# A change to a kernel

A Trainium2 kernel in raw Bass. Each change is traced through the code before it is run; then its result is given, and at the end why.

## The inputs

From the reference program:

~~~python
kernel_name = 'mk_metaformer_d1_conv_nchw512_582b3a'
~~~

The reference program's inputs, by name, type and shape:

~~~text
x: float32 [8, 512, 64, 64]
L0_conv_bias: float32 [512]
L0_conv_up_filter: float32 [12]
L0_conv_down_filter: float32 [12]
L0_ffn_gate_w: float32 [64, 512]
L0_ffn_gate_b: float32 [64]
L0_ffn_w1: float32 [64, 512, 256]
L0_ffn_w3: float32 [64, 512, 256]
L0_ffn_w2: float32 [64, 256, 512]
~~~

## The kernel

This version passes the check below. Parts that the changes do not touch are left out, as marked.

~~~python
import numpy as np
import concourse.bass as bass
import concourse.mybir as mybir
F32 = mybir.dt.float32
F16 = mybir.dt.float16
ALU = mybir.AluOpType
ACT = mybir.ActivationFunctionType
AX = mybir.AxisListType
P = 128
H = W = 64
UP = 138
MAIN = 128
REM = UP - MAIN
REMP = 16
VW = MAIN + REMP
TAPS = 12
TAIL = 5
CG = 8
JG = CG // 2
# ... lines 20 to 25 stand in the diff
def conv_phase(nc, x, bias, bias_cols, consts, out, scratch=()):
    from contextlib import ExitStack
    NI, C = x.shape[0], x.shape[1]
    G = C // CG
    NG = NI * G
    PAIRS = C // 2
    RING = 2 * PAIRS
# ... lines 33 to 38 stand in the diff
        def ps(name, shape):
            return ctx.enter_context(nc.psum_tensor(name, shape, F32))
        def sem(name):
            return ctx.enter_context(nc.semaphore(name))
        cw = {}
        shapes = {k: v.shape[1] for k, v in consts.items()}
        at = dict(zip(shapes, np.cumsum([0] + list(shapes.values())).tolist()))
        stage = sb("c_stage", [P, sum(shapes.values())])
        scaled = sb("c_scaled", [P, max(shapes.values())])
        for k, n in shapes.items():
            cw[k] = [sb(f"c_{k}_{q}", [P, n], F16) for q in ("hi", "lo")]
        up1 = [t[:, 0:2 * VW] for t in cw["up_rows"]]
# ... lines 51 to 56 left out
        corner_mask = cw["corner_mask"][0][:]
        ones_rows = cw["bias_ones"][0][:]
        pick_rows = cw["bias_pick"][0][:]
        bias_row = sb("bias_row", [P, C], F16)
        bias_col = sb("bias_col", [P, G], F16)
        b_row = sb("b_row", [P, C])
        b_col = sb("b_col", [P, G])
# ... lines 64 to 84 stand in the diff
        v_ps = ps("v_ps", [P, 2, 512])
        z_ps = ps("z_ps", [P, 3, 512])
        w_ps = ps("w_ps", [P, 512])
        r_ps = ps("r_ps", [P, 512])
# ... lines 89 to 138 stand in the diff
        block = ctx.enter_context(nc.Block())
        @block.sync
# ... lines 141 to 147 stand in the diff
                    sp.sem_inc(s_pass, 1)
                wait(sp, s_ld[s], (m - s) * 8)
# ... lines 150 to 164 stand in the diff
                    sp.dma_start(out_v[bass.ds(k * JG, JG)].rearrange("a p w -> p a w"),
                                 ob[:, u % 2]).then_inc(s_st[u % 2], 16)
            for m in range(AHEAD):
# ... lines 168 to 175 stand in the diff
                    for s in range(2):
                        load(i * 2 + s + AHEAD, s, False)
                        stores(i * 2 + s)
            if LOADS > 2 * LPI:
                with sp.Fori(fresh // 2, (LOADS - AHEAD) // 2) as i:
                    for s in range(2):
                        load(i * 2 + s + AHEAD, s, True)
                        stores(i * 2 + s)
            with sp.Fori(max(0, LOADS - AHEAD), LOADS) as c:
                stores(c)
# ... lines 186 to 245 stand in the diff
            for k, t in consts.items():
                act.dma_start(stage[:, at[k]:at[k] + shapes[k]], t).then_inc(s_const, 16)
            act.wait_ge(s_zero, 2)
# ... lines 249 to 314 stand in the diff
                dve.tensor_scalar(scaled[:, 0:n], stage[:, at[k]:at[k] + n], scale.get(k, 1.0), None, ALU.mult).then_inc(s_cv, 1)
                dve.wait_ge(s_cv, 3 * i + 1)
                dve.tensor_copy(cw[k][0][:], scaled[:, 0:n]).then_inc(s_cv, 1)
                dve.wait_ge(s_cv, 3 * i + 2)
                if k == "average":
                    dve.tensor_copy(average[:], scaled[:, 0:n]).then_inc(s_cv, 1)
                else:
                    dve.tensor_tensor(cw[k][1][:], scaled[:, 0:n], cw[k][0][:], ALU.subtract).then_inc(s_cv, 1)
                dve.wait_ge(s_cv, 3 * i + 3)
            n = 3 * len(shapes)
            dve.wait_ge(s_bias, 64)
            for src, dst in ((b_row, bias_row), (b_col, bias_col)):
                dve.tensor_scalar(src[:], src[:], -(2.0 ** 0.5), None, ALU.mult).then_inc(s_cv, 1)
                dve.wait_ge(s_cv, n + 1)
                dve.tensor_copy(dst[:], src[:]).then_inc(s_cv, 1)
# ... lines 330 to 355 stand in the diff
                dve.tensor_copy(st[:, 0:1, :], mom[:, 0:1, :]).then_inc(s_momr, 1)
                dve.tensor_tensor(mom[:, 0, :], mom[:, 0, :], mom[:, 0, :], ALU.mult).then_inc(s_momr, 1)
                dve.wait_ge(s_momr, 4 * n + 3)
                dve.tensor_tensor(mom[:, 1, :], mom[:, 1, :], mom[:, 0, :], ALU.subtract).then_inc(s_momr, 1)
                dve.wait_ge(s_momr, 4 * n + 4)
# ... lines 361 to 411 stand in the diff
            def mm(dst, a, b, first=False):
                return pe.matmul(dst, a, b, start=first, stop=False, skip_group_check=True)
            def split(dst, a, b, first=False):
                mm(dst, a[0], b[0], first)
# ... lines 416 to 431 stand in the diff
                              start=True, stop=False, skip_group_check=True)
                    for i in range(nmain):
                        ch = 3 * c + i
                        jp, jj, cp = ch // 4, ch // 2 % 2, ch % 2
                        m = split(z_ps[:, c, i * UP:(i + 1) * UP], [t[:, s, cp * MAIN:(cp + 1) * MAIN, jp] for t in VD],
                                  [t[:, jj, :] for t in up2])
                    if c == 2:
                        mm(z_ps[:, c, 2 * UP:3 * UP], pick_rows,
                           bias_col[:, bass.ds(g % G, 1)].broadcast_to([P, UP]))
                        for jj in range(2):
# ... lines 442 to 452 stand in the diff
                split(w_ps[:].rearrange("p (c h) -> p c h", c=CG)[:, :, H - TAIL:H],
                      [t[:, s, CG, 0:MAIN] for t in ZD], dn3r)
                split(r_ps[0:CG * REM, 0:H], [t[:, s].rearrange("p c r -> p (c r)") for t in ZT], dn3, True)
                split(r_ps[0:CG * REM, H - TAIL:H],
                      [t[:, s].rearrange("p c r -> p (c r)") for t in ZC], dn3c).then_inc(s_wmm, 1)
            def cols_down(g, s):
                pe.wait_ge(s_wl, 2 * g + 2)
                wait(pe, s_ob, g)
                for j in range(JG):
                    split(o_ps[:, j * W:(j + 1) * W], [t[:, s, 2 * j * H:(2 * j + 2) * H] for t in WD], dn4, j == 0)
                ov = o_ps[:, 0:JG * W].rearrange("p (j w) -> p j w", j=JG)
                for cp in range(2):
                    m = split(ov[64 * cp:64 * cp + 64, :, W - TAIL:W], [t[:, s, :] for t in RD],
# ... lines 466 to 481 stand in the diff
            pe.wait_ge(s_cv, 3 * len(shapes) + 6)
            over_groups(pe, lead, boundary)
def conv_layouts(up, down):
    u = np.zeros((UP, H), up.dtype)
    for t in range(TAPS):
        for h in range(H):
            u[2 * h + t, h] = up[t]
    d = np.zeros((H, UP), down.dtype)
# ... lines 490 to 494 left out
    a = np.zeros((2, H, 2 * VW), up.dtype)
    b = np.zeros((2, W, 2, UP), up.dtype)
    for q in range(2):
        a[q, :, q * MAIN:(q + 1) * MAIN] = ut[:, :MAIN]
        a[q, :, 2 * MAIN + q * REMP:2 * MAIN + q * REMP + REM] = ut[:, MAIN:]
# ... lines 500 to 502 left out
    c["down_main"] = dt[:MAIN].copy()
# ... lines 504 to 507 left out
    pick = np.zeros((P, 2, 2, REMP, 2), np.float32)
    for jj in range(2):
        for jp in range(2):
            for cp in range(2):
                ch = 4 * jp + 2 * jj + cp
                blk[jj, cp, :REM, jp, ch] = dt[MAIN:, H - TAIL:]
                cor[jj, cp, :REM, jp] = dt[MAIN:, H - TAIL:]
                mask[jj, cp, :, jp, ch] = 1
                pick[ch, jj, cp, :, jp] = 1
                pick[32 + ch, jj, cp, :, jp] = 1
    c["down_tail_block"] = blk.reshape(P, -1)
    c["down_tail_corner"] = cor.reshape(P, -1)
    cols = np.zeros((P, 2, JG, TAIL), down.dtype)
    for ch in range(CG):
        cols[ch * REM:(ch + 1) * REM, ch % 2, ch // 2] = dt[MAIN:, H - TAIL:]
    c["down_tail_cols"] = cols.reshape(P, -1)
    c["corner_mask"] = mask.reshape(P, -1)
    c["bias_pick"] = pick.reshape(P, -1)
    ones = np.zeros((P, P), np.float32)
    ones[0] = ones[32] = 1
    c["bias_ones"] = ones
    return c
# ... lines 530 to 536 stand in the diff
GROUPS, PICK_GROUPS, TOPK = 8, 4, 8
ROUTE_SCALE = 2.5
WSCALE = 64.0
CAP = 1024
# ... lines 541 to 543 left out
class Steps:
    def __init__(self, eng, sem):
        self.eng, self.sem, self.j, self.base = eng, sem, 0, 0
# ... lines 547 to 552 left out
    def sync(self, settle=False):
        self.eng.wait_ge(self.sem, self.base + self.j)
        if settle:
            self.eng.sem_inc(self.passed, 1)
    def end(self):
        assert self.j == self.per, (self.j, self.per)
# ... lines 559 to 566 left out
def route_phase(nc, out, gate_wt, gate_b, consts, xtok, xrows, slots, flags, executed):
    from contextlib import ExitStack
    U32, I32 = mybir.dt.uint32, mybir.dt.int32
    NI, C = out.shape[0], out.shape[1]
# ... lines 571 to 573 left out
    E = gate_wt.shape[1]
# ... lines 575 to 579 left out
    with ExitStack() as ctx:
        def sb(name, shape, dt=F32):
            return ctx.enter_context(nc.sbuf_tensor("r_" + name, shape, dt))
        def ps(name, shape):
            return ctx.enter_context(nc.psum_tensor("r_" + name, shape, F32))
        def sem(name):
            return ctx.enter_context(nc.semaphore("r_" + name))
        xs = sb("xs", [P, 2, KC, TOK])
        xt = sb("xt", [P, 2, TB, C])
        xn = sb("xn", [P, TB, C])
# ... lines 590 to 604 left out
        pos, over, slot = (sb(n, [P, TB, E]) for n in ("pos", "over", "slot"))
# ... lines 606 to 622 left out
        s_xt, s_sd, s_xh, s_sg = sem("xt_copied"), sem("std"), sem("x_hi"), sem("scores")
        s_flag, s_pass = sem("flag_set"), sem("pass")
# ... lines 625 to 643 left out
        def batches(eng, body):
            eng.wait_ge(s_prep, 7)
            for b in range(2):
                body(b, b)
                wait(eng, s_flag, b)
            def pair(i):
                for s in range(2):
                    b = i * 2 + s
                    go = eng.value_load(flags[0:1, bass.ds(b, 1)], min_val=0, max_val=1)
                    with eng.If(go):
                        body(b, s)
                        eng.wait_ge(s_flag, b)
                        eng.sem_inc(s_pass, 1)
            over_pairs(eng, flags, NI, BPI, pair)
        @block.vector
        def _(dve):
# ... lines 660 to 669 left out
            dve.tensor_scalar(limit[:], first_slot, float(CAP), None, ALU.add).then_inc(s_prep, 1)
# ... lines 671 to 675 left out
            def body(b, s):
# ... lines 677 to 691 left out
                wait(dve, s_xh, b)
                for i in range(TB):
                    at["xn"] = d.did(dve.tensor_scalar(xn[:, i], xt[:, s, i], mv[:, i, 0:1], rstd[:, i:i + 1],
                                                       ALU.subtract, ALU.mult))
# ... lines 696 to 700 left out
                dve.wait_ge(s_xh, b + 1)
# ... lines 702 to 762 left out
                dve.tensor_scalar(executed[:], executed[:], 1.0, None, ALU.add).then_inc(s_ii, 1)
                wait(dve, s_flag, b)
                dve.sem_inc(s_pass, 1)
# ... lines 766 to 779 left out
                if not isinstance(b, int):
                    before = dve.value_load(issued[0:1, s:s + 1], min_val=16, max_val=NB * 16 * TB * TOPK)
                    dve.wait_ge(s_sc[s], before)
                    dve.sem_inc(s_pass, 1)
                    dve.wait_ge(s_ranks, b - 1)
                    dve.sem_inc(s_pass, 1)
# ... lines 786 to 797 left out
        def _(sp):
            sp.dma_start(gw[:], gate_wt.rearrange("(k p) e -> p k e", p=P)).then_inc(s_in, 16)
            sp.dma_start(gb[:], gate_b.rearrange("(a e) -> a e", a=1).broadcast_to([P, E])).then_inc(s_in, 16)
# ... lines 801 to 808 left out
            def body(b, s):
                wait(sp, s_t, b)
                if not isinstance(b, int):
                    sp.sem_inc(s_pass, 1)
# ... lines 813 to 821 left out
        def _(pool):
            pool.wait_ge(s_init, 16)
            def body(b, s):
                pool.wait_ge(s_dd, b * DSTEPS + at["done"])
                pool.sem_inc(s_pass, 1)
# ... lines 827 to 833 left out
                pool.sem_inc(s_ranks, 1)
            batches(pool, body)
        @block.scalar
        def _(act):
            def body(b, s):
                act.wait_ge(s_t, b + 1)
                wait(act, s_stx[s], (b - s) * 8)
                act.activation(xt[:, s], t_ps[:], ACT.Copy).then_inc(s_xt, 1)
                act.wait_ge(s_dd, b * DSTEPS + at["ve"])
                act.activation(sd[:], ve[:], ACT.Sqrt).then_inc(s_sd, 1)
                act.wait_ge(s_dd, b * DSTEPS + at["xn"])
                wait(act, s_str[s], (b - s) * 8)
                act.activation(hi_part(s), xn[:], ACT.Copy).then_inc(s_xh, 1)
# ... lines 847 to 889 left out
        def _(sp):
# ... lines 891 to 895 left out
            sp.sem_inc(s_pass, 1)
        @block2.gpsimd
        def _(pool):
            for s in range(2):
                n = pool.value_load(issued[0:1, s:s + 1], min_val=16, max_val=NB * 16 * TB * TOPK)
                pool.wait_ge(s_sc[s], n)
                pool.sem_inc(s_pass, 1)
def route_consts(T, E):
    p = np.arange(P)
    before = (p[:, None] < p[None, :]).astype(np.float32)
# ... lines 906 to 908 left out
        before, np.ones((P, P), np.float32), np.eye(P, dtype=np.float32),
# ... lines 910 to 912 left out
def expert_phase(nc, w1, w3, w2, ident, slots, xrows, xtok):
    from contextlib import ExitStack
    U32 = mybir.dt.uint32
    E, C, M = w1.shape
    KC, MC = C // P, M // P
# ... lines 918 to 923 left out
    with ExitStack() as ctx:
        def sb(name, shape, dt=F32):
            return ctx.enter_context(nc.sbuf_tensor("e_" + name, shape, dt))
        def ps(name, shape):
            return ctx.enter_context(nc.psum_tensor("e_" + name, shape, F32))
        def sem(name):
            return ctx.enter_context(nc.semaphore("e_" + name))
# ... lines 931 to 937 left out
        xt = [sb(f"xt_{q}", [P, 2, KC, CAP], F16) for q in ("hi", "lo")]
        wf = [sb(f"{n}_f", [P, KC, M]) for n in ("w1", "w3")] + [sb("w2_f", [P, MC, C])]
        wh = [[sb(f"{n}_{q}", [P, 2, C * M // P], F16) for q in ("hi", "lo")] for n in ("w1", "w3", "w2")]
        silu = sb("silu", [P, 2, HALF])
        hf = sb("h", [P, 2, HALF])
        h16 = [sb(f"h_{q}", [P, 2, MC, CAP], F16) for q in ("hi", "lo")]
# ... lines 944 to 954 left out
        s_ymm, s_ye, s_yo, s_pass = sem("y_mm"), sem("y_even"), sem("y_odd"), sem("pass")
# ... lines 956 to 967 left out
        def _(sp):
# ... lines 969 to 978 left out
            def step(e, s):
# ... lines 980 to 983 left out
        def _(pool):
            def gather(e, s):
# ... lines 986 to 993 left out
                pool.sem_inc(s_pass, 1)
# ... lines 995 to 1001 left out
            def step(e, s):
# ... lines 1003 to 1009 left out
                for t in range(NT):
                    pool.wait_ge((s_ye, s_yo)[t % 2], e * (NT // 2) + t // 2 + 1)
                    pool.sem_inc(s_pass, 1)
                    pool.indirect_dma_start(xtok, bass.IndirectOffsetOnAxis(ap=scatter_ids[:, s, t:t + 1], axis=0),
                                            yb[:, s, t], None, compute_op=ALU.add).then_inc(s_sc[s], 16)
# ... lines 1015 to 1018 left out
        def _(act):
            def w_hi(e, s, j):
# ... lines 1021 to 1026 left out
                act.activation(wh[j][0][:, s], wf[j][:].rearrange("p k m -> p (k m)"), ACT.Copy,
                               scale=WSCALE).then_inc(s_whi, 1)
            def x_hi(e, s, n):
# ... lines 1030 to 1032 left out
                act.activation(xt[0][:, s, n % KC, n // KC * HALF:(n // KC + 1) * HALF], x_ps[:, 0],
                               ACT.Copy).then_inc(s_xhi, 1)
            def step(e, s):
                o = 1 - s
                for u in range(UNITS):
                    act.wait_ge(s_hmm, e * (2 * UNITS) + 2 * u + 1)
                    wait(act, s_hf, e * UNITS + u - 1)
                    act.activation(silu[:, u % 2], h_ps[:, u % 2, 0], ACT.Silu, scale=1 / WSCALE).then_inc(s_silu, 1)
# ... lines 1041 to 1045 left out
                    act.activation(h16[0][:, s, u % MC, u // MC * HALF:(u // MC + 1) * HALF], hf[:, u % 2],
                                   ACT.Copy).then_inc(s_hhi, 1)
# ... lines 1048 to 1051 left out
                for t in range(0, NT, 2):
                    act.wait_ge(s_ymm, e * NT + t + 1)
                    act.activation(yb[:, s, t], y_ps[:, 0], ACT.Copy, scale=wcol[:, s, t:t + 1]).then_inc(s_ye, 1)
# ... lines 1055 to 1060 left out
        def _(dve):
            def w_lo(e, s, j):
                dve.wait_ge(s_whi, 3 * e + j + 1)
                dve.scalar_tensor_tensor(out=wh[j][1][:, s], in0=wf[j][:].rearrange("p k m -> p (k m)"),
                                         scalar=WSCALE, in1=wh[j][0][:, s], op0=ALU.mult,
                                         op1=ALU.subtract).then_inc(s_wlo, 1)
# ... lines 1067 to 1071 left out
            def weight_col(e, s):
# ... lines 1073 to 1076 left out
                dve.tensor_copy(wcol[:, s].unsqueeze(2), rows[:, s, :, bass.ds(e + C, 1)]).then_inc(s_wc, 1)
            def step(e, s):
# ... lines 1079 to 1081 left out
                for u in range(UNITS):
# ... lines 1083 to 1087 left out
                    dve.scalar_tensor_tensor(out=hf[:, u % 2], in0=h_ps[:, u % 2, 1], scalar=1 / WSCALE,
                                             in1=silu[:, u % 2], op0=ALU.mult, op1=ALU.mult).then_inc(s_hf, 1)
# ... lines 1090 to 1093 left out
                    dve.tensor_tensor(h16[1][:, s, u % MC, half], hf[:, u % 2], h16[0][:, s, u % MC, half],
                                      ALU.subtract).then_inc(s_hlo, 1)
# ... lines 1096 to 1099 left out
                for t in range(1, NT, 2):
                    dve.wait_ge(s_ymm, e * NT + t + 1)
                    dve.tensor_scalar(yb[:, s, t], y_ps[:, 1], wcol[:, s, t:t + 1], None, ALU.mult).then_inc(s_yo, 1)
# ... lines 1103 to 1111 left out
        def _(pe):
# ... lines 1113 to 1123 left out
            def products(e, s, u, j):
                wait(pe, s_hf, e * UNITS + u - 1)
                half = slice(u // MC * HALF, (u // MC + 1) * HALF)
                for k in range(KC):
                    for a, b in ((0, 0), (0, 1), (1, 0)):
                        col = k * M + u % MC * P
# ... lines 1130 to 1132 left out
            def step(e, s):
# ... lines 1134 to 1159 left out
def finish_phase(nc, ident, xtok, flags, executed, out):
    from contextlib import ExitStack
    C = out.shape[1]
# ... lines 1163 to 1167 left out
    with ExitStack() as ctx:
        def sem(name):
            return ctx.enter_context(nc.semaphore("f_" + name))
# ... lines 1171 to 1177 left out
        s_st, s_pass = [sem("stored0"), sem("stored1")], sem("pass")
# ... lines 1179 to 1193 left out
        def _(sp):
            sp.dma_start(ident_f[:], ident).then_inc(s_in, 16)
            def body(i, b, s):
                wait(sp, s_t[s], i)
                sp.sem_inc(s_pass, 1)
# ... lines 1199 to 1202 left out
        def _(pool):
            def body(i, b, s):
                pool.wait_ge(s_hi[s], i + 1)
                pool.wait_ge(s_lo[s], i + 1)
                pool.dma_start(pixels(b), chan[:, s]).then_inc(s_st[s], 16)
# ... lines 1208 to 1221 left out
        def _(act):
            def body(i, b, s):
                act.wait_ge(s_t[s], i + 1)
                wait(act, s_st[s], i * 16)
                act.activation(chan[:, s, 0:KC // 2], t_ps[:, s, 0:KC // 2], ACT.Copy).then_inc(s_hi[s], 1)
            batches(act, body)
        @block.vector
        def _(dve):
            def body(i, b, s):
                dve.wait_ge(s_t[s], i + 1)
                wait(dve, s_st[s], i * 16)
# ... lines 1233 to 1237 left out
        def _(sp):
            n = sp.value_load(executed[:], min_val=2, max_val=NB)
            for s in range(2):
                sp.wait_ge(s_st[s], ((n + 1 - s) // 2) * 16)
            sp.sem_inc(s_pass, 1)
def metaformer(nc, x, bias, bias_cols, gate_wt, gate_b, w1, w3, w2, moe_consts, *rest):
    out = rest[-1]
    consts = dict(zip(CONV_CONSTS, rest[:-1]))
    NI, C = x.shape[0], x.shape[1]
    E = w1.shape[0]
# ... lines 1248 to 1261 left out
def kernel(x, L0_conv_bias, L0_conv_up_filter, L0_conv_down_filter, L0_ffn_gate_w, L0_ffn_gate_b,
# ... lines 1263 to 1266 left out
    C = x.shape[1]
    T = x.shape[0] * x.shape[2] * x.shape[3]
    E = L0_ffn_gate_w.shape[0]
# ... lines 1270 to 1283 left out
~~~

## The check

Each version is built for the chip and then run in the instruction-level simulator with its race detector on. The run must end, and the outputs must be finite and agree with the reference within bounds. A version can fail by a data race, a semaphore race, a deadlock, NaN or inf, wrong values, a read of memory that it has not written, or a refusal by the build. The simulator fills memory that was never written with NaN and refuses most reads of bytes that still belong to an earlier tile.

## Change 1, to the kernel above

~~~diff
--- before.py
+++ after.py
@@ -20,6 +20,8 @@
 LN_EPS = 1e-6
 CLAMP = 256.0
 FILL = 2
+SPAN = 32
+PART = SPAN * JG // 2
 def wait(eng, sem, value):
     if not (isinstance(value, int) and value <= 0):
         eng.wait_ge(sem, value)
@@ -33,6 +35,7 @@
     x_v = x.rearrange("n (j q) h w -> (n j) (q h) w", q=2)
     out_v = out.rearrange("n (j q) h w -> (n j) (q h) w", q=2)
     CH = 4
+    NCH = G // SPAN
     with ExitStack() as ctx:
         def sb(name, shape, dt=F32):
             return ctx.enter_context(nc.sbuf_tensor(name, shape, dt))
@@ -64,21 +67,24 @@
         average = sb("average", [P, P])
         zeros = sb("zeros", [P, FILL * 576])
         ring = sb("x_ring", [P, RING, W])
-        acc_x = sb("acc_x", [P, JG, W])
-        acc_sq = sb("acc_sq", [P, JG, W])
+        parts = sb("parts", [P, NCH, W, 6])
+        means2 = sb("means2", [P, NCH, W, 2])
         sums = sb("sums", [P, 2, W])
         mom = sb("moments", [P, 2, W])
         std = sb("std", [P, W])
         stats = sb("stats", [P, 2, 2, W])
-        sq = sb("sq", [P, 2, JG, W])
-        xn = sb("xn", [P, 2, JG, W])
-        XD = [sb(f"x16_{q}", [P, 2, JG, W], F16) for q in ("hi", "lo")]
+        xc = sb("x_less_mean", [P, 2 * JG, W])
+        xn = sb("xn", [P, 2, 2 * JG, W])
+        XD = [sb(f"x16_{q}", [P, 2, 2 * JG, W], F16) for q in ("hi", "lo")]
         VD = [sb(f"v16_{q}", [P, 2, 2 * VW, 2], F16) for q in ("hi", "lo")]
         zr = sb("z_relu", [P, 3, 3 * UP])
         zk = sb("z_leaky", [P, 2, 9 * UP])
-        ZD = [sb(f"z16_{q}", [P, 2, 9, UP], F16) for q in ("hi", "lo")]
-        ZT = [sb(f"zt16_{q}", [P, 2, CG, REM], F16) for q in ("hi", "lo")]
-        ZC = [sb(f"zc16_{q}", [P, 2, CG, REM], F16) for q in ("hi", "lo")]
+        Z16 = sb("z16", [P, 2, 2, 9, UP], F16)
+        ZD = [Z16[:, :, q] for q in range(2)]
+        ZT16 = sb("zt16", [P, 2, 2, CG, REM], F16)
+        ZT = [ZT16[:, :, q] for q in range(2)]
+        ZC16 = sb("zc16", [P, 2, 2, CG, REM], F16)
+        ZC = [ZC16[:, :, q] for q in range(2)]
         WD = [sb(f"w16_{q}", [P, 2, CG * H], F16) for q in ("hi", "lo")]
         RD = [sb(f"r16_{q}", [CG * REM, 2, H], F16) for q in ("hi", "lo")]
         ob = sb("out_sb", [P, 2, JG, W])
@@ -89,50 +95,46 @@
         o_ps = ps("o_ps", [P, 512])
         s_const, s_cv, s_bias = sem("const_loaded"), sem("const_split"), sem("bias_split")
         s_zero, s_ld = sem("zeroed"), [sem("x_loaded_even"), sem("x_loaded_odd")]
-        s_sq, s_asq, s_ax, s_ax2, s_az = (sem("squared"), sem("sq_added"), sem("x_added"),
-                                           sem("x_added_by_pool"), sem("acc_zeroed"))
-        s_sum, s_mom, s_momr, s_var, s_std, s_stat = (sem("sums_ready"), sem("moments_mm"), sem("moments_read"),
-                                                      sem("var_ready"), sem("std_ready"), sem("stats_ready"))
+        s_part, s_sum = sem("parts_ready"), sem("sums_ready")
+        s_mom, s_momr, s_var, s_std, s_stat = (sem("moments_mm"), sem("moments_read"), sem("var_ready"),
+                                               sem("std_ready"), sem("stats_ready"))
         s_xc, s_xn, s_xh, s_xl = sem("x_centered"), sem("x_normed"), sem("x_hi"), sem("x_lo")
         s_vmm, s_vh, s_vl = sem("v_mm"), sem("v_hi"), sem("v_lo")
-        s_zmm, s_zr, s_zk, s_zh, s_zl, s_zc = (sem("z_mm"), sem("z_relu_done"), sem("z_leaky_done"),
-                                               sem("z_hi"), sem("z_lo"), sem("z_corner"))
-        s_zt, s_clip = [sem("z_rest_cols_hi"), sem("z_rest_cols_lo")], sem("z_clipped")
+        s_zmm, s_zr, s_zk = sem("z_mm"), sem("z_relu_done"), sem("z_leaky_done")
+        s_zh, s_zl, s_zc = sem("z_hi"), sem("z_lo"), sem("z_corner")
+        s_clip = sem("z_clipped")
         s_wmm, s_wh, s_wl = sem("w_mm"), sem("w_hi"), sem("w_lo")
         s_omm, s_ob, s_pass = sem("o_mm"), sem("out_ready"), sem("pass")
         s_st, s_fill = [sem("stored_even"), sem("stored_odd")], sem("scratch_zeroed")
-        FIRST = 10
-        LAG = 6
+        FIRST = 12
+        LAG = 10
         def over_groups(eng, lead, boundary):
             boundary(0)
             for k in range(FIRST):
-                lead(k, k % 2, NI > 1)
-            with eng.Fori(FIRST // 2, G // 2) as i:
-                lead(i * 2, 0, NI > 1)
-                lead(i * 2 + 1, 1, NI > 1)
+                lead(k, k % 4, NI > 1)
+            with eng.Fori(FIRST // 4, G // 4) as i:
+                for u in range(4):
+                    lead(i * 4 + u, u, NI > 1)
             if NI > 2:
                 with eng.Fori(1, NI - 1) as n:
                     boundary(n)
-                    with eng.Fori(0, G // 2) as i:
-                        lead(n * G + i * 2, 0, True)
-                        lead(n * G + i * 2 + 1, 1, True)
+                    with eng.Fori(0, G // 4) as i:
+                        for u in range(4):
+                            lead(n * G + i * 4 + u, u, True)
             if NI > 1:
                 boundary(NI - 1)
-                with eng.Fori((NI - 1) * G // 2, NG // 2) as i:
-                    lead(i * 2, 0, False)
-                    lead(i * 2 + 1, 1, False)
+                with eng.Fori((NI - 1) * G // 4, NG // 4) as i:
+                    for u in range(4):
+                        lead(i * 4 + u, u, False)
             for k in range(NG, NG + LAG):
-                lead(k, k % 2, False)
+                lead(k, k % 4, False)
         def live(k):
             return not isinstance(k, int) or 0 <= k < NG
         def gated(k, lag):
             g = k - lag
             return g, live(g)
-        JP = JG // 2
-        def slot(k):
-            return bass.ds((k % (2 * G)) * JG, JG)
-        def slot_part(k, a, b):
-            return bass.ds((k % (2 * G)) * JG + a, b - a)
+        def slot(k, n=1):
+            return bass.ds((k % (2 * G)) * JG, n * JG)
         def x_loaded(eng, q):
             eng.wait_ge(s_ld[0], (q + 2 * CH) // (2 * CH) * 16)
             wait(eng, s_ld[1], (q + CH) // (2 * CH) * 16)
@@ -141,7 +143,7 @@
         def _(sp):
             LPI = G // CH
             LOADS = NI * LPI
-            AHEAD = LPI + 4
+            AHEAD = LPI + 10
             def load(m, s, reused):
                 if reused:
                     sp.wait_ge(s_ob, m * CH - 2 * G + CH)
@@ -150,15 +152,13 @@
                 a = m * (CH * JG)
                 sp.dma_start(ring[:, bass.ds(a % RING, CH * JG), :],
                              x_v[bass.ds(a, CH * JG)].rearrange("a p w -> p a w")).then_inc(s_ld[s], 16)
-            def zero_rows(c):
+            def zero_rows():
                 for t in scratch:
                     n = t.shape[1]
-                    sp.dma_start(t[bass.ds(c * (P * FILL), P * FILL), :].rearrange("(p a) c -> p (a c)", p=P),
-                                 zeros[:, 0:FILL * n]).then_inc(s_fill, 16)
-            pieces = [t.shape[0] // (P * FILL) for t in scratch]
-            assert all(n >= LOADS for n in pieces)
+                    for c in range(CAP // (P * FILL)):
+                        sp.dma_start(t[bass.ds(t.shape[0] - CAP + c * (P * FILL), P * FILL), :]
+                                     .rearrange("(p a) c -> p (a c)", p=P), zeros[:, 0:FILL * n]).then_inc(s_fill, 16)
             def stores(c):
-                zero_rows(c)
                 for u in range(CH):
                     k = c * CH + u
                     sp.wait_ge(s_ob, k + 1)
@@ -168,8 +168,7 @@
                 if m < LOADS:
                     load(m, m % 2, False)
             sp.wait_ge(s_zero, 3)
-            for c in range(LOADS, max(pieces, default=0)):
-                zero_rows(c)
+            zero_rows()
             fresh = max(0, min(LOADS, 2 * LPI) - AHEAD)
             if fresh:
                 with sp.Fori(0, fresh // 2) as i:
@@ -186,60 +185,47 @@
             for s in range(2):
                 sp.wait_ge(s_st[s], 16 * (NG // 2))
             if scratch:
-                sp.wait_ge(s_fill, 16 * sum(pieces))
+                sp.wait_ge(s_fill, 16 * len(scratch) * (CAP // (P * FILL)))
         @block.gpsimd
         def _(pool):
             pool.memset(b_row[:], 0.0).then_inc(s_zero, 1)
             pool.memset(b_col[:], 0.0).then_inc(s_zero, 1)
             pool.memset(zeros[:], 0.0).then_inc(s_zero, 1)
-            def add_x(q):
-                x_loaded(pool, q)
-                wait(pool, s_ax2, q)
-                pool.tensor_tensor(acc_x[:, JP:JG], acc_x[:, JP:JG], ring[:, slot_part(q, JP, JG), :],
-                                   ALU.add).then_inc(s_ax2, 1)
             def boundary(n):
-                pool.wait_ge(s_az, 2 * n + 4)
                 pool.wait_ge(s_stat, n + 1)
                 pool.sem_inc(s_pass, 1)
                 state["n"] = n
-            def lead(k, s, stats_too):
-                g, on = gated(k, 0)
+            def lead(k, u, stats_too):
+                g, on = gated(k, 8)
+                s = u % 2
                 if on:
-                    wait(pool, s_xl, g - 1)
-                    if not isinstance(g, int):
-                        pool.sem_inc(s_pass, 1)
-                    st = stats[:, bass.ds(state["n"] % 2, 1)]
-                    pool.tensor_tensor(xn[:, s], ring[:, slot(g), :],
-                                       st[:, :, 0:1, :].rearrange("p a b w -> p (a b) w").broadcast_to([P, JG, W]),
-                                       ALU.subtract).then_inc(s_xc, 1)
-                    pool.wait_ge(s_xc, g + 1)
-                    if not isinstance(g, int):
-                        pool.sem_inc(s_pass, 1)
-                    pool.tensor_tensor(xn[:, s], xn[:, s],
-                                       st[:, :, 1:2, :].rearrange("p a b w -> p (a b) w").broadcast_to([P, JG, W]),
-                                       ALU.mult).then_inc(s_xn, 1)
-                g, on = gated(k, 0)
-                if on and stats_too:
-                    add_x(g + G)
-                g, on = gated(k, 4)
-                if on:
-                    pool.wait_ge(s_zh, g + 1)
+                    pool.wait_ge(s_clip, g + 1)
                     wait(pool, s_wmm, g - 1)
-                    pool.tensor_tensor(ZD[1][:, s].rearrange("p a b -> p (a b)"), zk[:, s],
-                                       ZD[0][:, s].rearrange("p a b -> p (a b)"), ALU.subtract).then_inc(s_zl, 1)
-                    for q in range(2):
-                        if q:
-                            pool.wait_ge(s_zl, g + 1)
-                        src = ZD[q][:, s, 8:9, MAIN:UP]
-                        pool.tensor_tensor(ZC[q][:, s], src.broadcast_to([P, CG, REM]),
-                                           corner_mask.rearrange("p (c r) -> p c r", r=REM),
-                                           ALU.mult).then_inc(s_zc, 1)
+                    pool.scalar_tensor_tensor(out=ZD[1][:, s].rearrange("p a b -> p (a b)"), in0=zk[:, s], scalar=CLAMP,
+                                              in1=ZD[0][:, s].rearrange("p a b -> p (a b)"), op0=ALU.min,
+                                              op1=ALU.subtract).then_inc(s_zl, 1)
+                    pool.wait_ge(s_zl, g + 1)
+                    pool.tensor_tensor(ZC16[:, s], Z16[:, s, :, CG:CG + 1, MAIN:UP].broadcast_to([P, 2, CG, REM]),
+                                       corner_mask.rearrange("p (a c r) -> p a c r", a=1, r=REM)
+                                       .broadcast_to([P, 2, CG, REM]), ALU.mult).then_inc(s_zc, 1)
+                    pool.tensor_copy(ZT16[:, s], Z16[:, s, :, 0:CG, MAIN:UP]).then_inc(s_zc, 1)
+                st = stats[:, bass.ds(state["n"] % 2, 1)]
+                if s == 0:
+                    g, on = gated(k, 0)
+                    if on:
+                        wait(pool, s_xn, g // 2)
+                        pool.tensor_tensor(xc[:], ring[:, slot(g, 2), :],
+                                          st[:, :, 0:1, :].rearrange("p a b w -> p (a b) w").broadcast_to([P, 2 * JG, W]),
+                                          ALU.subtract).then_inc(s_xc, 1)
+                else:
+                    g, on = gated(k, 1)
+                    if on:
+                        pool.wait_ge(s_xc, g // 2 + 1)
+                        wait(pool, s_xl, (g - 2) // 2)
+                        pool.tensor_tensor(xn[:, u // 2], xc[:],
+                                          st[:, :, 1:2, :].rearrange("p a b w -> p (a b) w").broadcast_to([P, 2 * JG, W]),
+                                          ALU.mult).then_inc(s_xn, 1)
             state = {}
-            pool.wait_ge(s_az, 2)
-            for q in range(CH):
-                add_x(q)
-            with pool.Fori(CH, G) as q:
-                add_x(q)
             over_groups(pool, lead, boundary)
         @block.scalar
         def _(act):
@@ -249,66 +235,43 @@
             for r in (0, 32):
                 act.dma_start(b_row[r:r + 1, :], bias.rearrange("(a c) -> a c", a=1)).then_inc(s_bias, 16)
                 act.dma_start(b_col[r:r + CG, :], bias_cols).then_inc(s_bias, 16)
-            def square(q, s):
-                x_loaded(act, q)
-                wait(act, s_asq, q - 1)
-                act.activation(sq[:, s], ring[:, slot(q), :], ACT.Square).then_inc(s_sq, 1)
             def boundary(n):
                 act.wait_ge(s_var, n + 1)
                 act.activation(std[:], mom[:, 1, :], ACT.Sqrt).then_inc(s_std, 1)
-            def lead(k, s, stats_too):
-                o = 1 - s
-                g, on = gated(k, 4)
+            def lead(k, u, stats_too):
+                s, o = u % 2, 1 - u % 2
+                g, on = gated(k, 7)
                 if on:
-                    for c in range(3):
-                        act.wait_ge(s_zmm, 3 * g + c + 1)
-                        wait(act, s_zk, 3 * (g - 1) + c + 1)
-                        act.activation(zr[:, c], z_ps[:, c, 0:3 * UP], ACT.Relu, scale=0.2).then_inc(s_zr, 1)
+                    act.wait_ge(s_zmm, g + 1)
+                    wait(act, s_zk, g)
+                    act.activation(zr[:], z_ps[:, :, 0:3 * UP], ACT.Relu, scale=0.2).then_inc(s_zr, 1)
                 g, on = gated(k, 5)
                 if on:
-                    act.wait_ge(s_zl, g + 1)
-                    wait(act, s_wmm, g - 1)
-                    act.activation(ZT[1][:, o], ZD[1][:, o, 0:CG, MAIN:UP], ACT.Copy).then_inc(s_zt[1], 1)
-                g, on = gated(k, 3)
-                if on:
                     act.wait_ge(s_vmm, g + 1)
-                    wait(act, s_zmm, 3 * (g - 1))
+                    wait(act, s_zmm, g - 1)
                     act.activation(VD[0][:, o].rearrange("p i a -> p a i"), v_ps[:, :, 0:2 * VW],
                                    ACT.Copy).then_inc(s_vh, 1)
-                g, on = gated(k, 1)
-                if on:
-                    act.wait_ge(s_xn, g + 1)
-                    wait(act, s_vmm, g - 1)
-                    act.activation(XD[0][:, o], xn[:, o], ACT.Copy).then_inc(s_xh, 1)
-                g, on = gated(k, 0)
-                if on and stats_too:
-                    square(g + G, s)
-                g, on = gated(k, 4)
-                if on:
-                    act.wait_ge(s_clip, g + 1)
-                    wait(act, s_wmm, g - 1)
-                    wait(act, s_zc, 2 * (g - 1))
-                    act.activation(ZD[0][:, s].rearrange("p a b -> p (a b)"), zk[:, s], ACT.Copy).then_inc(s_zh, 1)
-                g, on = gated(k, 5)
+                if s == 0:
+                    g, on = gated(k, 2)
+                    if on:
+                        act.wait_ge(s_xn, g // 2 + 1)
+                        wait(act, s_vmm, g - 2)
+                        act.activation(XD[0][:, 1 - u // 2], xn[:, 1 - u // 2], ACT.Copy).then_inc(s_xh, 1)
+                g, on = gated(k, 9)
                 if on:
                     act.wait_ge(s_wmm, g + 1)
                     wait(act, s_omm, g - 1)
                     act.activation(WD[0][:, o], w_ps[:], ACT.Copy).then_inc(s_wh, 1)
                     act.activation(RD[0][:, o], r_ps[0:CG * REM, 0:H], ACT.Copy).then_inc(s_wh, 1)
-                g, on = gated(k, 4)
+                g, on = gated(k, 7)
                 if on:
-                    act.wait_ge(s_zh, g + 1)
-                    act.activation(ZT[0][:, s], ZD[0][:, s, 0:CG, MAIN:UP], ACT.Copy).then_inc(s_zt[0], 1)
-            for q in range(CH):
-                square(q, q % 2)
-            with act.Fori(CH // 2, G // 2) as i:
-                for s in range(2):
-                    square(i * 2 + s, s)
+                    act.wait_ge(s_zk, g + 1)
+                    wait(act, s_wmm, g - 1)
+                    wait(act, s_zc, 2 * (g - 1))
+                    act.activation(ZD[0][:, o].rearrange("p a b -> p (a b)"), zk[:, o], ACT.Copy).then_inc(s_zh, 1)
             over_groups(act, lead, boundary)
         @block.vector
         def _(dve):
-            dve.memset(acc_x[:], 0.0).then_inc(s_az, 1)
-            dve.memset(acc_sq[:], 0.0).then_inc(s_az, 1)
             scale = {"up_rows": 2.0, "up_cols": -2.0 * 2.0 ** 0.5, "down_main_neg": -1.0, "down_tail_cols": -1.0}
             dve.wait_ge(s_const, 16 * len(shapes))
             for i, (k, n) in enumerate(shapes.items()):
@@ -330,26 +293,32 @@
                 dve.wait_ge(s_cv, n + 2)
                 dve.tensor_tensor(dst[32:64, :], src[32:64, :], dst[32:64, :], ALU.subtract).then_inc(s_cv, 1)
                 n += 3
-            def add_sq(q, s):
-                dve.wait_ge(s_sq, q + 1)
-                wait(dve, s_asq, q)
-                dve.tensor_tensor(acc_sq[:], acc_sq[:], sq[:, s], ALU.add).then_inc(s_asq, 1)
-                x_loaded(dve, q)
-                wait(dve, s_ax, q)
-                dve.tensor_tensor(acc_x[:, 0:JP], acc_x[:, 0:JP], ring[:, slot_part(q, 0, JP), :],
-                                  ALU.add).then_inc(s_ax, 1)
+            def part(n, k, u):
+                if u == 0:
+                    x_loaded(dve, n * G + k // SPAN * SPAN + (SPAN - 1))
+                for w in range(2):
+                    col = k % SPAN * 2 + w
+                    dve.bn_stats(parts[:, bass.ds(k // SPAN, 1), bass.ds(col, 1), :].rearrange("p a w f -> p (a w f)"),
+                                 ring[:, bass.ds((n % 2) * PAIRS + (k // SPAN) * (SPAN * JG), SPAN * JG), bass.ds(col, 1)]
+                                 .rearrange("p j w -> p (j w)")).then_inc(s_part, 1)
             def boundary(n):
-                dve.wait_ge(s_ax, n * G + G)
-                dve.wait_ge(s_ax2, n * G + G)
-                dve.wait_ge(s_asq, n * G + G)
-                dve.tensor_reduce(sums[:, 0, :], acc_x[:].rearrange("p j w -> p w j"), AX.X, ALU.add).then_inc(s_sum, 1)
-                dve.tensor_reduce(sums[:, 1, :], acc_sq[:].rearrange("p j w -> p w j"), AX.X, ALU.add).then_inc(s_sum, 1)
-                dve.wait_ge(s_sum, 2 * n + 2)
-                dve.memset(acc_x[:], 0.0).then_inc(s_az, 1)
-                dve.memset(acc_sq[:], 0.0).then_inc(s_az, 1)
+                dve.wait_ge(s_part, (n + 1) * (NCH * W))
+                dve.sem_inc(s_pass, 1)
+                fields = parts[:].rearrange("p a w (o f) -> p a w o f", f=3)
+                mean, spread = fields[:, :, :, :, 1:2], fields[:, :, :, :, 2:3]
+                dve.tensor_reduce(sums[:, 0, :], mean.rearrange("p a w o f -> p w a (o f)"), AX.XY, ALU.add).then_inc(s_sum, 1)
+                dve.tensor_tensor(means2[:], mean.rearrange("p a w o f -> p a w (o f)"),
+                                  mean.rearrange("p a w o f -> p a w (o f)"), ALU.mult).then_inc(s_sum, 1)
+                dve.wait_ge(s_sum, 4 * n + 2)
+                dve.scalar_tensor_tensor(out=means2[:], in0=spread.rearrange("p a w o f -> p a w (o f)"), scalar=1.0 / PART,
+                                         in1=means2[:], op0=ALU.mult, op1=ALU.add).then_inc(s_sum, 1)
+                dve.wait_ge(s_sum, 4 * n + 3)
+                dve.tensor_reduce(sums[:, 1, :], means2[:].rearrange("p a w o -> p w a o"), AX.XY, ALU.add).then_inc(s_sum, 1)
+                state["n"] = n
                 dve.wait_ge(s_mom, n + 1)
                 if not isinstance(n, int) or n:
-                    dve.wait_ge(s_xn, n * G)
+                    dve.wait_ge(s_xn, n * (G // 2))
+                    dve.sem_inc(s_pass, 1)
                 st = stats[:, bass.ds(n % 2, 1)].rearrange("p a b w -> p (a b) w")
                 dve.tensor_copy(mom[:], r_ps[:, 2 * W:4 * W].rearrange("p (a w) -> p a w", a=2)).then_inc(s_momr, 1)
                 dve.wait_ge(s_momr, 4 * n + 1)
@@ -361,51 +330,51 @@
                 dve.tensor_scalar(mom[:, 1, :], mom[:, 1, :], 0.0, LN_EPS, ALU.max, ALU.add).then_inc(s_var, 1)
                 dve.wait_ge(s_std, n + 1)
                 dve.reciprocal(st[:, 1:2, :], std[:].unsqueeze(1)).then_inc(s_stat, 1)
-            def lead(k, s, stats_too):
-                o = 1 - s
-                g, on = gated(k, 4)
+            def lead(k, u, stats_too):
+                s, o = u % 2, 1 - u % 2
+                g, on = gated(k, 0)
+                if on and stats_too:
+                    part(state["n"] + 1, g % G, u)
+                if s == 1:
+                    g, on = gated(k, 3)
+                    if on:
+                        dve.wait_ge(s_xh, g // 2 + 1)
+                        dve.tensor_tensor(XD[1][:, 1 - u // 2], xn[:, 1 - u // 2], XD[0][:, 1 - u // 2],
+                                          ALU.subtract).then_inc(s_xl, 1)
+                g, on = gated(k, 7)
                 if on:
+                    dve.wait_ge(s_zr, g + 1)
                     wait(dve, s_zl, g - 1)
-                    for c in range(3):
-                        dve.wait_ge(s_zr, 3 * g + c + 1)
-                        dve.scalar_tensor_tensor(out=zk[:, s, c * 3 * UP:(c + 1) * 3 * UP], in0=z_ps[:, c, 0:3 * UP],
-                                                 scalar=-CLAMP, in1=zr[:, c], op0=ALU.max,
-                                                 op1=ALU.min).then_inc(s_zk, 1)
-                    dve.wait_ge(s_zk, 3 * g + 3)
-                    dve.tensor_scalar(zk[:, s], zk[:, s], CLAMP, None, ALU.min).then_inc(s_clip, 1)
-                g, on = gated(k, 3)
+                    dve.scalar_tensor_tensor(out=zk[:, o].rearrange("p (a b) -> p a b", a=3), in0=z_ps[:, :, 0:3 * UP],
+                                             scalar=-CLAMP, in1=zr[:], op0=ALU.max, op1=ALU.min).then_inc(s_zk, 1)
+                g, on = gated(k, 5)
                 if on:
                     dve.wait_ge(s_vh, g + 1)
                     dve.tensor_tensor(VD[1][:, o].rearrange("p i a -> p a i"), v_ps[:, :, 0:2 * VW],
                                       VD[0][:, o].rearrange("p i a -> p a i"),
                                       ALU.subtract).then_inc(s_vl, 1)
-                g, on = gated(k, 1)
-                if on:
-                    dve.wait_ge(s_xh, g + 1)
-                    wait(dve, s_vmm, g - 1)
-                    dve.tensor_tensor(XD[1][:, o], xn[:, o], XD[0][:, o], ALU.subtract).then_inc(s_xl, 1)
-                g, on = gated(k, 0)
-                if on and stats_too:
-                    add_sq(g + G, s)
-                g, on = gated(k, 6)
-                if on:
-                    dve.wait_ge(s_omm, g + 1)
-                    wait(dve, s_st[s], 8 * (g - s))
-                    dve.tensor_tensor(ob[:, s], o_ps[:, 0:JG * W].rearrange("p (j w) -> p j w", j=JG),
-                                      ring[:, slot(g), :], ALU.add).then_inc(s_ob, 1)
-                g, on = gated(k, 5)
+                g, on = gated(k, 9)
                 if on:
                     dve.wait_ge(s_wh, 2 * g + 1)
                     dve.tensor_tensor(WD[1][:, o], w_ps[:], WD[0][:, o], ALU.subtract).then_inc(s_wl, 1)
                     dve.wait_ge(s_wh, 2 * g + 2)
                     dve.tensor_tensor(RD[1][:, o], r_ps[0:CG * REM, 0:H], RD[0][:, o],
                                       ALU.subtract).then_inc(s_wl, 1)
-            dve.wait_ge(s_az, 2)
-            for q in range(CH):
-                add_sq(q, q % 2)
-            with dve.Fori(CH // 2, G // 2) as i:
-                for s in range(2):
-                    add_sq(i * 2 + s, s)
+                g, on = gated(k, 10)
+                if on:
+                    dve.wait_ge(s_omm, g + 1)
+                    wait(dve, s_st[s], 8 * (g - s))
+                    dve.tensor_tensor(ob[:, s], o_ps[:, 0:JG * W].rearrange("p (j w) -> p j w", j=JG),
+                                      ring[:, slot(g), :], ALU.add).then_inc(s_ob, 1)
+                g, on = gated(k, 7)
+                if on:
+                    dve.wait_ge(s_zh, g + 1)
+                    hi = Z16[:, o, 0].rearrange("p a b -> p (a b)")
+                    dve.tensor_scalar(hi, hi, CLAMP, None, ALU.min).then_inc(s_clip, 1)
+            state = {"n": -1}
+            with dve.Fori(0, G // 4) as i:
+                for u in range(4):
+                    part(0, i * 4 + u, u)
             over_groups(dve, lead, boundary)
         @block.tensor
         def _(pe):
@@ -416,16 +385,17 @@
                 mm(dst, a[0], b[1])
                 return mm(dst, a[1], b[0])
             def rows_up(g, s):
-                pe.wait_ge(s_xl, g + 1)
+                pe.wait_ge(s_xl, g // 2 + 1)
                 wait(pe, s_vl, g)
                 for jp in range(2):
+                    j = s % 2 * JG + 2 * jp
                     m = split(v_ps[:, jp, 0:2 * VW],
-                              [t[:, s, 2 * jp:2 * jp + 2, :].rearrange("p j w -> p (j w)") for t in XD], up1, True)
+                              [t[:, s // 2, j:j + 2, :].rearrange("p j w -> p (j w)") for t in XD], up1, True)
                 m.then_inc(s_vmm, 1)
             def cols_up(g, s):
                 pe.wait_ge(s_vl, g + 1)
+                wait(pe, s_zr, g)
                 for c in range(3):
-                    wait(pe, s_zk, 3 * (g - 1) + c + 1)
                     nmain = min(3, CG - 3 * c)
                     pe.matmul(z_ps[:, c, 0:nmain * UP], ones_rows,
                               bias_row[:, bass.ds((g % G) * CG + 3 * c, nmain)].unsqueeze(2).broadcast_to([P, nmain, UP]),
@@ -442,11 +412,9 @@
                             m = split(z_ps[64 * jj:64 * jj + 64, c, 2 * UP:3 * UP],
                                       [t[:, s, 2 * MAIN:2 * VW, :].rearrange("p i a -> p (i a)") for t in VD],
                                       [t[:, jj, :] for t in up2])
-                    m.then_inc(s_zmm, 1)
+                m.then_inc(s_zmm, 1)
             def rows_down(g, s):
                 pe.wait_ge(s_zc, 2 * g + 2)
-                for q in range(2):
-                    pe.wait_ge(s_zt[q], g + 1)
                 wait(pe, s_wl, 2 * g)
                 for ch in range(CG):
                     split(w_ps[:, ch * H:(ch + 1) * H], [t[:, s, ch, 0:MAIN] for t in ZD], dn3, ch == 0)
@@ -466,16 +434,16 @@
                               [t[0:CG * REM, cp, :] for t in dn4r])
                 m.then_inc(s_omm, 1)
             def boundary(n):
-                pe.wait_ge(s_sum, 2 * n + 2)
+                pe.wait_ge(s_sum, 4 * n + 4)
                 if not isinstance(n, int) or n:
-                    pe.wait_ge(s_wl, 2 * (n * G - 5))
+                    pe.wait_ge(s_wl, 2 * (n * G - 9))
                 pe.matmul(r_ps[:, 2 * W:4 * W], average[:], sums[:].rearrange("p a w -> p (a w)"),
                           start=True, stop=True, skip_group_check=True).then_inc(s_mom, 1)
                 pe.wait_ge(s_var, n + 1)
                 pe.sem_inc(s_pass, 1)
-            def lead(k, s, stats_too):
-                o = 1 - s
-                for lag, step, par in ((5, rows_down, o), (6, cols_down, s), (3, cols_up, o), (2, rows_up, s)):
+            def lead(k, u, stats_too):
+                o, s = 1 - u % 2, u % 2
+                for lag, step, par in ((9, rows_down, o), (10, cols_down, s), (4, rows_up, u), (6, cols_up, s)):
                     g, on = gated(k, lag)
                     if on:
                         step(g, par)
@@ -530,7 +498,7 @@
 def average_matrix(C):
     a = np.zeros((2, H, 2, H), np.float32)
     for h in range(H):
-        a[:, h, :, h] = 1.0 / C
+        a[:, h, :, h] = PART / C
     return a.reshape(P, P)
 TB = 4
 TOK = TB * P
~~~

### Trace

1. Hunks in order.
- Constants SPAN=32, PART=64, and NCH=G/SPAN.
- Buffers: acc_x, acc_sq and sq go. `parts`, `means2` and `xc` come. xn and XD double. ZD, ZT and ZC become views of Z16, ZT16 and ZC16.
- Semaphores: s_part is added; s_sq, s_asq, s_ax, s_ax2, s_az and s_zt go. FIRST=12, LAG=10, loops step by 4.
- SP: AHEAD becomes LPI+10, and only the last CAP scratch rows are zeroed.
- Pool: pairs for xc and xn; z-lo, ZC and ZT at lag 8.
- ACT: one zr per group, new lags, no squares.
- DVE: bn_stats parts, new boundary, one zk per group, in-place clip of hi.
- PE: rows_up moves before cols_up, s_zmm counts once per group, `wait(pe, s_zr, g)` replaces the s_zk wait, lags become 9, 10, 4, 6.
- average_matrix uses PART/C.

2. Statistics. Each `bn_stats` reads SPAN*JG = 128 values and yields two halves of 64. Does PART match? Means sum over 2*NCH halves, `spread` is scaled by 1/64, and the matrix multiplies by 64/C, giving mean and E[x²]. Columns: `k % SPAN * 2 + w` covers 0..63 over 32 groups for each `k // SPAN`. Boundary waits `(n + 1) * (NCH * W)`, and each group makes two increments, so G*2 = NCH*64. It balances.

3. Load gating, with C=512 as the kernel name suggests: G=64, LPI=16, AHEAD=26. Can part stall? At k=0 image 1 needs groups to 95, and the prefetch covers 104. At k=32 it needs load 31, issued at c=5 after stores 0..4, which need s_ob 20. DVE has by then done ob groups 0..21, so s_ob is 22. Image 1 at k=96 needs load 47, hence s_ob 84, with 86 done. No stall there.

4. x pairs. At k=4, u=0, pool writes xc for groups 4,5 after `wait(pool, s_xn, g // 2)`. At k=5 it writes xn slot 0 after s_xl ≥ 1, so DVE has finished pair 0. ACT at k=6, u=2, takes g=4 and slot `1 - u // 2` = 0, after s_vmm ≥ 2 (groups 0,1, the old contents of the slot). DVE at k=7 writes XD[1] slot 0. PE at k=8, u=0, uses slot 0. Producers and readers agree, and the missing s_vmm wait on DVE is carried by s_xh.

5. z slots. For g: DVE zk waits `s_zl, g - 1`, so pool has finished g-2. ACT hi waits s_zk, s_wmm g-1 and s_zc 2(g-1). DVE clips after s_zh; pool waits s_clip and computes lo. rows_down waits s_zc 2g+2, which covers ZC and ZT, both issued after the s_zl wait. The removed s_zt waits lose nothing, since the copies now count in s_zc. Slot parity at lags 7, 8 and 9 is o, s, o, consistent.

6. Is there a cyclic wait? PE at k: rows_down(k-9) needs pool at k-1, which needs DVE's clip at k-2. DVE at k needs s_omm for k-10 and ACT's zh at k. ACT at k needs rows_down(k-9) and the zk that DVE issues earlier in the same trip. PE's rows_up at k needs vl(k-5), fed by ACT in that trip. No cycle appears.

7. z_ps reuse. Two engines read it: ACT in `act.activation(zr[:], z_ps[:, :, 0:3 * UP]...).then_inc(s_zr, 1)` and DVE in `in0=z_ps[:, :, 0:3 * UP]` with s_zk. PE used to wait on s_zk, and now waits `wait(pe, s_zr, g)`. That proves only ACT's read of g-1. DVE's read of g-1 itself starts after `dve.wait_ge(s_zr, g + 1)` for that group, so the same count releases both PE's overwrite and DVE's read. What else holds PE back?

8. Middle trip k=g+6. PE runs rows_up(g+2) before cols_up(g), with `wait(pe, s_vl, g)`, here s_vl ≥ g+2. That is vl(g+1), at DVE trip g+1+5 = g+6. In this trip DVE issues zk(g-1) (lag 7) before vl(g+1) (lag 5). The Trainium skill describes the VectorE queue as strict FIFO, so this wait covers the z_ps read. First trip with a predecessor: k=7, cols_up(1), rows_up(3) needs vl(2) at DVE trip 7, after zk(0). The steady loop is closed through rows_up.

9. Last trips. `for k in range(NG, NG + LAG)` passes integers, and gated drops dead groups. At k=NG+3 rows_up(NG-1) still runs, and cols_up(NG-3) is covered. At k=NG+4 rows_up would be group NG, not live, so its s_vl wait vanishes. cols_up(NG-2) remains, with s_vl ≥ NG-1 and s_zr ≥ NG-2. vl(NG-2) is at DVE trip NG+3, whose zk is NG-4. The needed read, zk(NG-3), is in trip NG+4.

10. Do PE's other waits at k=NG+4 reach that trip? rows_down(NG-5) waits s_zc for NG-5 (pool trip NG+3, clip in DVE trip NG+2) and s_wl 2(NG-5), wl(NG-6), DVE trip NG+3. cols_down(NG-6) waits s_wl for NG-6, same trip, and s_ob NG-6, ob(NG-7), DVE trip NG+3. All precede zk(NG-3). So `pe.matmul(z_ps[:, c, ...]` with start=True may write while DVE still reads banks 0 to 2. k=NG+5 repeats it: cols_up(NG-1) against zk(NG-2). The Trainium skill calls a TensorE write beside a VectorE access to one bank and quadrant a PSUM collision, with no arbitration.

11. Remaining places. Boundary on PE waits `s_wl, 2 * (n * G - 9)`, matching wl(nG-10), issued in trip nG-1, so r_ps is free. Pool's new operands are all SBUF. New buffers add about 6 KiB net; the total cannot be formed because constant widths are left out. Zeroing only the last CAP rows depends on route and expert lines left out.

12. Weighing: every steady trip is ordered by rows_up's s_vl wait, but the drain trips k=NG+4 and NG+5 lack it, leaving z_ps overwritten by PE with nothing ordering it after DVE's read. Both are released by the same s_zr count, so the overlap is also likely in time. No earlier build fault, hang or wrong count was found. The forecast is a data race on z_ps.

Verdict before the run: it fails with a data race (chance of passing: 13 in 100).

### Result

The version was refused by the build.

~~~text
ValueError: I-462: Engine Pool is invalid for TensorScalarPtr instruction. Must be DVE. A scalar_tensor_tensor runs only on the Vector engine (DVE), and the compiler refuses the program. Use nc.vector.scalar_tensor_tensor
  line 189, in conv_phase: @block.gpsimd
  line 229, in _: over_groups(pool, lead, boundary)
  line 114, in over_groups: lead(k, k % 4, NI > 1)
  line 204, in lead: pool.scalar_tensor_tensor(out=ZD[1][:, s].rearrange("p a b -> p (a b)"), in0=zk[:, s], scalar=CLAMP,
~~~

## Trying a fix

The build refuses I-462, the `pool.scalar_tensor_tensor`: the instruction runs only on DVE. Line 204 is the statement that change 1 put in Pool's `lead`, computing min(zk, CLAMP) - hi; lines 114, 189 and 229 are its callers. Before the change DVE clipped zk and Pool only subtracted with `tensor_tensor`. The repair must supply a clipped zk without this opcode on Pool. DVE can clip zk just after hi: its s_zh wait proves that ACT has read zk. s_clip then rises twice per group, so Pool must wait for 2g+2. This leaves the subtraction on Pool. The other printed scalar_tensor_tensor calls are on DVE. Separately, the z_ps overlap of steps 9 and 10 stands: cols_up must wait on s_zk, count g, which follows both engines' reads of group g-1.

~~~diff
--- before.py
+++ after.py
@@ -200,9 +200,8 @@
                 s = u % 2
                 if on:
-                    pool.wait_ge(s_clip, g + 1)
+                    pool.wait_ge(s_clip, 2 * g + 2)
                     wait(pool, s_wmm, g - 1)
-                    pool.scalar_tensor_tensor(out=ZD[1][:, s].rearrange("p a b -> p (a b)"), in0=zk[:, s], scalar=CLAMP,
-                                              in1=ZD[0][:, s].rearrange("p a b -> p (a b)"), op0=ALU.min,
-                                              op1=ALU.subtract).then_inc(s_zl, 1)
+                    pool.tensor_tensor(ZD[1][:, s].rearrange("p a b -> p (a b)"), zk[:, s],
+                                       ZD[0][:, s].rearrange("p a b -> p (a b)"), ALU.subtract).then_inc(s_zl, 1)
                     pool.wait_ge(s_zl, g + 1)
                     pool.tensor_tensor(ZC16[:, s], Z16[:, s, :, CG:CG + 1, MAIN:UP].broadcast_to([P, 2, CG, REM]),
@@ -372,4 +371,5 @@
                     hi = Z16[:, o, 0].rearrange("p a b -> p (a b)")
                     dve.tensor_scalar(hi, hi, CLAMP, None, ALU.min).then_inc(s_clip, 1)
+                    dve.tensor_scalar(zk[:, o], zk[:, o], CLAMP, None, ALU.min).then_inc(s_clip, 1)
             state = {"n": -1}
             with dve.Fori(0, G // 4) as i:
@@ -395,5 +395,5 @@
             def cols_up(g, s):
                 pe.wait_ge(s_vl, g + 1)
-                wait(pe, s_zr, g)
+                wait(pe, s_zk, g)
                 for c in range(3):
                     nmain = min(3, CG - 3 * c)
~~~

Pool keeps only a subtraction of a form it ran before, and both DVE clips precede it through s_clip 2g+2. The next zk write to that slot waits for s_zl, so it follows Pool's read. PE now waits for zk(g-1), issued in the same trip from work of earlier trips, so no cycle forms. The refusal stopped the build before the new access patterns of bn_stats and the register waits on Pool were tested; these carry the remaining risk. Chance of passing: 70 in 100.

The patched version passed the check.

The pass confirms that the refusal is gone and that the two-per-group s_clip count holds in the simulator; the patched version was not run on a chip. The patch cures the fault but gives up the fused clamp and subtraction for one more DVE instruction. Clamping `zk` before ACT reads it would also serve. "from work of earlier trips" is false: zk(g-1) waits for ACT's `zr` of the same trip. No run tested the s_zk hunk alone, so the z_ps race is not proven.

## Why change 1 failed

The rule comes from the message: this opcode belongs to the Vector engine, whatever memory its operands use. Before the change the clamp was a DVE instruction and Pool's part was a plain `tensor_tensor`, a form the build accepted. The unrolled `lead` first emits the illegal instruction at k = 8, where `gated(k, 8)` makes group 0 live. The build stops there, so the forecast race was never reached.

On a chip. The build refuses this version, so no program exists and nothing reaches a chip.

The trace in hindsight. Step 11 stopped short. Its sentence "Pool's new operands are all SBUF" is true, but it tests only where the operands lie and leaves open whether the opcode itself is legal on Pool. Step 5 had spoken only of "pool waits s_clip and computes lo", without quoting the instruction. Step 12 then stated that no build fault had been found.

The printed code gave a signal: the diff replaces `pool.tensor_tensor` by an instruction that every other printed line issues on `dve`, as in `dve.scalar_tensor_tensor(out=wh[j][1][:, s]...)`. That pattern raises the question but does not prove the rule, which the message states.

The recount of steps 9 and 10 holds: at trip NG+4 none of PE's waits reaches the zk of group NG-3. Step 8 leans on a strict FIFO queue to treat an earlier DVE read as finished, not on a wait on that read's own count. The patched version has that wait, but no run tested the race without it. A build refusal is met before any race, so the verdict was right that the version fails and wrong about the kind of failure.

To carry over. When a change issues an opcode on an engine that did not run it before, by fusing instructions or by moving one, check that the engine accepts that opcode, apart from whether its operands are reachable. Here `scalar_tensor_tensor` is refused on Pool, where `tensor_tensor` is accepted.
